# A change to a kernel

A Trainium2 kernel in raw Bass. Each change is traced through the code before it is run; then its result is given, and at the end why.

## The inputs

From the reference program:

~~~python
kernel_name = 'mk_adj_ffn_d4_adj_256_5ec9c3'
~~~

The reference program's inputs, by name, type and shape:

~~~text
x: float32 [1024, 256]
adj: int32 [1024, 1024]
L0_gnn_neigh: float32 [1024, 256]
L0_gnn_edge_emb: float32 [100000, 32]
L0_gnn_Wx1: float32 [256, 32]
L0_gnn_bx1: float32 [32]
L0_gnn_Wx2: float32 [32, 32]
L0_gnn_bx2: float32 [32]
L0_gnn_Wn1: float32 [256, 32]
L0_gnn_bn1: float32 [32]
L0_gnn_Wn2: float32 [32, 32]
L0_gnn_bn2: float32 [32]
L0_gnn_We: float32 [32, 32]
L0_gnn_be: float32 [32]
L0_gnn_Wv: float32 [256, 128]
L0_gnn_bv: float32 [128]
L0_gnn_Wfe: float32 [32, 128]
L0_gnn_bfe: float32 [128]
L0_gnn_Wfx: float32 [256, 128]
L0_gnn_bfx: float32 [128]
L0_ffn_gate_w: float32 [256, 16]
L0_ffn_gate_b: float32 [16]
L0_ffn_w1: float32 [16, 256, 512]
L0_ffn_b1: float32 [16, 512]
L0_ffn_w2: float32 [16, 512, 256]
L0_ffn_b2: float32 [16, 256]
L0_ffn_gamma: float32 [256]
L0_ffn_beta: float32 [256]
L1_gnn_W: float32 [256, 256]
L1_gnn_a_src: float32 [4, 64]
L1_gnn_a_dst: float32 [4, 64]
L1_ffn_gate_w: float32 [256, 8]
L1_ffn_gate_b: float32 [8]
L1_ffn_W1: float32 [8, 256, 512]
L1_ffn_b1: float32 [8, 512]
L1_ffn_W2: float32 [8, 512, 256]
L1_ffn_b2: float32 [8, 256]
L2_gnn_w1: float32 [256, 256]
L2_gnn_w2: float32 [256, 256]
L2_gnn_w3: float32 [256, 256]
L2_gnn_bias: float32 [256]
L2_ffn_Wr: float32 [256, 8]
L2_ffn_W1s: float32 [256, 1024]
L2_ffn_b1s: float32 [1024]
L2_ffn_W2s: float32 [1024, 256]
L2_ffn_b2s: float32 [256]
L2_ffn_W1p: float32 [8, 256, 1024]
L2_ffn_b1p: float32 [8, 1024]
L2_ffn_W2p: float32 [8, 1024, 256]
L2_ffn_b2p: float32 [8, 256]
L3_gnn_W: float32 [256, 256]
L3_gnn_a: float32 [512, 1]
L3_gnn_wtrans: float32 [512, 256]
L3_ffn_gate_w: float32 [256, 16]
L3_ffn_gate_b: float32 [16]
L3_ffn_w1: float32 [16, 256, 512]
L3_ffn_w2: float32 [16, 256, 512]
L3_ffn_w3: float32 [16, 512, 256]
~~~

## The kernel

This version passes the check below. Parts that the changes do not touch are left out, as marked.

~~~python
import concourse.bass as bass
from concourse import mybir
from contextlib import ExitStack
P = 128
N = 1024
NT = N // P
D = 256
DC = D // P
EPS = 1e-5
MASKED = -1e30
UN_NARROW, UN_WIDE = 4, 2
HEAD = 2
def build(nc, A, out):
    F32, BF16, I32, U32 = mybir.dt.float32, mybir.dt.bfloat16, mybir.dt.int32, mybir.dt.uint32
    F32R = mybir.dt.float32r
    ALU, ACT, AX = mybir.AluOpType, mybir.ActivationFunctionType, mybir.AxisListType
    def max_tiles(experts):
        return (2 * N + experts * (P - 1)) // P
    def loop_tiles(experts, un):
        return -(-max_tiles(experts) // un) * un
    SLOTS = max(loop_tiles(16, UN_NARROW), loop_tiles(8, UN_WIDE)) * P
    xn_rows = nc.dram_tensor("xn_rows", [N, D], F32, kind="Internal").ap()
    OWN = 2 * N
    y_rows = nc.dram_tensor("y_rows", [OWN + SLOTS, D], F32, kind="Internal").ap()
    top = ExitStack()
    with top:
        def keep(name, shape, dt=F32):
            return top.enter_context(nc.sbuf_tensor(name, shape, dt))
        x = keep("x", [P, NT, D])
        xn = keep("xn", [P, NT, D + 1])
        xnT = keep("xnT", [P, DC, N])
        neg = keep("neg", [P, NT, N])
# ... lines 33 to 42 stand in the diff
        power = keep("power", [P, NT, 1])
        wts = keep("wts", [P, 2, NT])
        etab = keep("etab", [1, 32], I32)
        more = keep("more", [1, 1], I32)
        table = keep("table", [P, 32 + UN_NARROW], U32)
        dest = keep("dest", [P, 32], U32)
# ... lines 49 to 55 stand in the diff
        sems = []
        class Phase:
            def __init__(self, name, side="left"):
                self.name, self.side, self.ctx = name, side, ExitStack()
            def __enter__(self):
                return self
            def sb(self, name, shape, dt=F32):
                return self.ctx.enter_context(nc.sbuf_tensor(f"{self.name}_{name}", shape, dt, side=self.side))
# ... lines 64 to 74 left out
            def link(ins):
                count[0] += 1
                ins.then_inc(sem, 1)
                eng.wait_ge(sem, count[0])
            return link
        def bc(ap, shape):
            return ap.to_broadcast(shape)
# ... lines 82 to 88 left out
        def norm_vector(dve, link, var_ready, rstd_ready, xn_ready):
# ... lines 90 to 96 left out
            for t in range(NT):
                nc.vector.tensor_scalar(xn[:, t, 0:D], x[:, t, :], mean_var[:, t, 0:1], rstd[:, t, :],
                                        ALU.subtract, ALU.mult).then_inc(xn_ready, 1)
        def rouse(ps, count):
            for n in range(count):
                nc.tensor.matmul(ps, ones_b[:, :], ones_b[:, :], start=True, stop=True)
        def norm_tensor(pe, tps, xn_ready, tp_ready, xnT_ready, idle=0):
            rouse(tps[1][:, 0, :], idle)
# ... lines 105 to 116 left out
        class RowNorm:
# ... lines 118 to 133 left out
            def norm(self, dve, t):
                dve.wait_ge(self.rstd_ready, t + 1)
                nc.vector.tensor_scalar(xn[:, t, 0:D], x[:, t, :], mean_var[:, t, 0:1], rstd[:, t, :],
                                        ALU.subtract, ALU.mult).then_inc(self.xn_ready, 1)
            def turn(self, pe, t):
                n = len(self.tp)
                pe.wait_ge(self.xn_ready, t + 1)
                if t >= n:
                    pe.wait_ge(self.xnT_ready, t - n + 1)
                for c in range(DC):
                    ins = nc.tensor.transpose(self.tp[t % n][:, c, :], xn[:, t, c * P:(c + 1) * P], ident[:, :])
                ins.then_inc(self.turned, 1)
            def place(self, act, t):
# ... lines 147 to 149 left out
        class Front(RowNorm):
# ... lines 151 to 159 left out
            def load(self, sp):
                sp.dma_start(self.gw[:, :, :], A[self.gw_name].rearrange("(c p) n -> p c n", p=P)).then_inc(self.loaded, 16)
                if self.gb_name:
                    sp.dma_start(self.gb[:, :], A[self.gb_name].unsqueeze(0).to_broadcast([P, self.E]))\
# ... lines 164 to 191 left out
        class WeightedSum:
            def __init__(self, ph, room):
                K = 2
                self.K = K
                self.yg = [room[t % len(room)][:, t // len(room) * K * D:(t // len(room) + 1) * K * D]
# ... lines 197 to 199 left out
            def load(self, sp):
                y_v = y_rows[0:self.K * N, :].rearrange("(k t p) d -> p t k d", p=P, t=NT)
                for t in range(NT):
                    sp.dma_start(self.yg[t], y_v[:, t, :, :]).then_inc(self.loaded[t], 16)
            def add(self, dve, link, t, acc, base):
                dve.wait_ge(self.loaded[t], 16)
                link(nc.vector.scalar_tensor_tensor(out=acc, in0=self.yg[t][:, 0, :], scalar=wts[:, 0, t:t + 1],
                                                    in1=base, op0=ALU.mult, op1=ALU.add))
                nc.vector.scalar_tensor_tensor(out=acc, in0=self.yg[t][:, 1, :], scalar=wts[:, 1, t:t + 1],
                                               in1=acc, op0=ALU.mult, op1=ALU.add).then_inc(self.ready, 1)
        class LastLayer:
            base = x
# ... lines 212 to 236 left out
        class Handover:
            base = x
            def vector_early(self, dve):
                pass
            def attach(self, ph, sums, pT, pY, pH):
                self.sums, self.linked = sums, ph.sem("sums_linked")
                self.spare = pY[0][:, 0:P]
                self.norm = RowNorm(ph, [q[:, :, :] for q in pT])
            def rows(self, dve, link):
# ... lines 246 to 255 left out
        def constants_gpsimd(pool, iota_i, iota_pi, made):
            link = linker(pool, made)
            link(nc.gpsimd.iota(iota_pi[:, :], pattern=[[1, 1]], base=0, channel_multiplier=1))
            link(nc.gpsimd.iota(iota_i[:, :], pattern=[[1, P]], base=0, channel_multiplier=0))
            link(nc.gpsimd.memset(ident[:, :], 0.0))
            link(nc.gpsimd.affine_select(out=ident[:, :], in_=ident[:, :], compare_op=ALU.not_equal, fill=1.0,
                                         base=0, pattern=[[-1, P]], channel_multiplier=1))
            link(nc.gpsimd.memset(before_b[:, :], 1.0))
            link(nc.gpsimd.affine_select(out=before_b[:, :], in_=before_b[:, :], compare_op=ALU.is_gt, fill=0.0,
                                         base=0, pattern=[[1, P]], channel_multiplier=-1))
        def constants_vector(dve, link, iota_i, iota_pi, lane_i, turn_i, made, roused):
            nc.vector.memset(ones_b[:, :], 1.0).then_inc(roused, 1)
            nc.vector.memset(table[:, :], 0)
            nc.vector.memset(power[:, :, :], -0.5).then_inc(roused, 1)
            nc.vector.memset(xn[:, :, D:D + 1], 1.0)
            dve.wait_ge(made, 2)
            nc.vector.tensor_copy(iota_p[:, :], iota_pi[:, :])
            for un in (UN_NARROW, UN_WIDE):
                nc.vector.tensor_scalar(lane_i[un][:, :], iota_i[:, 0:32], un - 1, None, ALU.bitwise_and)
# ... lines 275 to 293 stand in the diff
            g = [ph.sb(f"g{n}", [P, N]) for n in range(4)]
            t2 = [ph.sb(f"t2{n}", [P, N]) for n in range(4)]
            lm = [ph.sb(f"lm{n}", [P, N]) for n in range(2)]
            pT = [ph.sb(f"pT{n}", [P, NT, P]) for n in range(2)]
            small = ph.sb("small", [P, 4, units])
# ... lines 299 to 310 left out
            def _(dve):
                link = linker(dve, vec_done)
                def mask(u):
# ... lines 314 to 318 left out
                    nc.vector.tensor_tensor_reduce(
                        out=g[u % 4][:, :], in0=rows(u), in1=neg[:, u // heads, :], scale=1.0, scalar=-3e38,
# ... lines 321 to 346 left out
            def _(pool):
                link = linker(pool, pool_done)
                for u in range(units):
                    c = slice(u, u + 1)
                    pool.wait_ge(maxed, u + 1)
                    link(nc.gpsimd.tensor_scalar(bent[:, c], gm[:, c], -slope, rest[:, c], ALU.mult, ALU.add))
                    link(nc.gpsimd.tensor_scalar(b1[:, c], gm[:, c], -1.0, bent[:, c], ALU.mult,
                                                 ALU.max if lowest(u) else ALU.min))
                    nc.gpsimd.tensor_tensor(b2[:, c], b1[:, c], rest[:, c], ALU.subtract).then_inc(biased, 1)
# ... lines 356 to 391 left out
            def _(pe):
                if "tensor" in extra:
                    extra["tensor"](pe)
                def turn(u):
                    pe.wait_ge(shifted, u + 1)
                    for hf in range(2):
                        if u >= deep:
                            pe.wait_ge(exped, 2 * (u - deep) + hf + 1)
                        for c in range(hf * NT // 2, (hf + 1) * NT // 2):
                            ins = nc.tensor.transpose(tp[u % deep][:, c, :], lm[u % 2][:, c * P:(c + 1) * P],
                                                      ident[:, :])
                        ins.then_inc(turned, 1)
                def weigh(u):
                    k, part = divmod(u, group)
                    if k >= 2 and part == 0:
                        pe.wait_ge(finished, k - 1)
                    for c in range(NT):
                        if c % (NT // 2) == 0:
                            pe.wait_ge(exped, 2 * u + c // (NT // 2) + 1)
                        ins = nc.tensor.matmul(o[k % 2][:, part, 0:width], pT[u % 2][:, c, :], values(u, c),
# ... lines 412 to 428 left out
        def attend(block, ph, front, heads, slope, lowest, rows, rest, values, width, finish, scores, done, free=0,
                   settle=None, more=(), group=1):
# ... lines 431 to 512 left out
        def graph0(gate_of):
            HID, OUT, ED = 32, 128, 32
            with Phase("g0") as ph:
# ... lines 516 to 521 left out
                with Phase("p0") as pp:
# ... lines 523 to 665 left out
                    def _(dve):
# ... lines 667 to 679 left out
                        nc.vector.tensor_copy(wer[:, :, :], bc(we[:, :].unsqueeze(1), [HID, 2, HID])).then_inc(repeated, 1)
# ... lines 681 to 729 left out
        class BeforeGraph1(Handover):
            H, DH, SLOPE = 4, 64, 0.2
            base = xn
            def __init__(self, ph):
                H, DH = self.H, self.DH
# ... lines 735 to 745 left out
                self.columns, self.valued = ph.sem("columns"), ph.sem("valued")
# ... lines 747 to 758 left out
            def prefetch(self, sp):
# ... lines 760 to 762 left out
                for dst, name in ((self.gamma, "L0_ffn_gamma"), (self.beta, "L0_ffn_beta")):
                    sp.dma_start(dst[:, :], A[name].unsqueeze(0).to_broadcast([P, D])).then_inc(self.post_loaded, 16)
# ... lines 765 to 795 left out
            def project(self, pe, t):
                H = self.H
# ... lines 798 to 805 left out
                ins.then_inc(self.columns, 1)
# ... lines 807 to 814 left out
            def scalar(self, act):
                H, DH, SLOPE = self.H, self.DH, self.SLOPE
                nc.scalar.activation(spent[:, :], power[:, 0, :], ACT.Exp)
                def keep(t):
                    act.wait_ge(self.columns, t + 1)
                    nc.scalar.activation(self.dst[:, :, t * P:(t + 1) * P], self.pd[t % 2][:, :, :], ACT.Copy)\
                        .then_inc(self.columns_kept, 1)
                    act.wait_ge(self.valued, t + 1)
                    nc.scalar.activation(self.rest[:, t, :], self.pv[t % 2][:, D:D + H], ACT.Copy, scale=1.0 - SLOPE)
                    nc.scalar.activation(self.V[:, t, :, 0:DH], self.pv[t % 2][:, 0:D].rearrange("p (h d) -> p h d", h=H),
                                         ACT.Copy).then_inc(self.values_kept, 1)
# ... lines 826 to 830 left out
            def vector_early(self, dve):
                H, DH = self.H, self.DH
# ... lines 833 to 835 left out
                for k in range(2):
                    part = slice(k * DH, (k + 1) * DH)
# ... lines 838 to 841 left out
            def vector(self, dve):
# ... lines 843 to 846 left out
                nc.vector.tensor_copy(self.wab[:, :, :, :], bc(self.pw[:, :, :, 1:2], [P, DC, H, P])).then_inc(self.spread, 1)
# ... lines 848 to 855 left out
                def raised(t):
# ... lines 857 to 860 left out
                    nc.vector.scalar_tensor_tensor(out=x[:, t, :], in0=z, scalar=self.p_rstd[:, t:t + 1], in1=x[:, t, :],
                                                   op0=ALU.mult, op1=ALU.add).then_inc(self.x_ready, 1)
# ... lines 863 to 874 left out
        def graph1(before, gate_of):
            H, DH, SLOPE = before.H, before.DH, before.SLOPE
            rest, dst, V = before.rest, before.dst, before.V
            with Phase("g1") as ph:
                r, part = ph.sb("r", [P, NT, H, 1]), [ph.sb(f"part{n}", [P, H, DH]) for n in range(2)]
# ... lines 880 to 891 left out
        def graph2(gate_of, own_weights):
            KINDS = 3
            with Phase("g2") as ph:
# ... lines 895 to 904 left out
                loaded, vd, mm, split = ph.sem("loaded"), ph.sem("vd"), ph.sem("mm"), ph.sem("split")
# ... lines 906 to 915 left out
                def _(sp):
# ... lines 917 to 919 left out
                    sp.dma_start(bias[:, :], A["L2_gnn_bias"].unsqueeze(0).to_broadcast([P, D])).then_inc(loaded, 16)
# ... lines 921 to 931 left out
                def _(pe):
                    norm_tensor(pe, tps, xn_ready, tp_ready, xnT_ready, 56)
                    pe.wait_ge(loaded, 16 * (KINDS + 1))
                    for t in range(NT):
# ... lines 936 to 942 left out
                        ins.then_inc(mm, 1)
# ... lines 944 to 978 left out
                def _(dve):
# ... lines 980 to 984 left out
                    def take(t):
                        dve.wait_ge(mm, t + 1)
                        if t >= 2:
                            dve.wait_ge(rounded, t - 1)
                        nc.vector.tensor_scalar(first12[t % 2][:, :, :].bitcast(I32),
                                                psh[t % 2][:, 0:KINDS, :].bitcast(I32),
                                                -(1 << 12), None, ALU.bitwise_and).then_inc(cut, 1)
                        dve.wait_ge(cut, t + 1)
                        nc.vector.tensor_tensor(low[:, t, :, :], psh[t % 2][:, 0:KINDS, :], first12[t % 2][:, :, :],
                                                ALU.subtract).then_inc(split, 1)
# ... lines 995 to 1021 left out
        class BeforeGraph3(Handover):
            EARLY = NT // 2
            def __init__(self, ph, room):
                self.V = room
                self.projected, self.placed = ph.sem("projected"), ph.sem("placed")
# ... lines 1027 to 1035 left out
                self.columns, self.owns, self.kept = ph.sem("columns"), ph.sem("owns"), ph.sem("dst_kept")
# ... lines 1037 to 1050 left out
            def tensor(self, pe):
# ... lines 1052 to 1060 left out
                for t in range(NT + 1):
                    if t < NT:
                        self.norm.turn(pe, t)
                    if t >= 1:
# ... lines 1065 to 1069 left out
                        if t % (NT // 2) == 0:
                            ins.then_inc(self.columns, 1)
# ... lines 1072 to 1078 left out
                        if t - 1 < self.EARLY:
                            if t >= 3:
                                pe.wait_ge(self.placed, t - 2)
# ... lines 1082 to 1089 left out
            def scalar(self, act):
                nc.scalar.activation(spent[:, :], power[:, 0, :], ACT.Exp)
                for t in range(NT + 1):
                    if t < NT:
                        self.norm.place(act, t)
                    if t == NT // 2 + 1:
                        self.keep(act, 0)
                    if t == NT:
                        self.keep(act, 1)
                    if 1 <= t <= self.EARLY:
                        act.wait_ge(self.projected, t)
                        self.keep_values(self.pv[(t - 1) % 2].rearrange("p (k d) -> p k d", k=2), t - 1).then_inc(self.placed, 1)
# ... lines 1102 to 1104 left out
            def keep(self, act, hf):
                act.wait_ge(self.columns, hf + 1)
                ps, q = self.half(hf)
                nc.scalar.activation(self.dst[:, 0, q], ps, ACT.Copy).then_inc(self.kept, 1)
            def vector(self, dve):
# ... lines 1110 to 1115 left out
                nc.vector.tensor_copy(self.wab[:, :, :], bc(self.wa[:, :, 1:2], [P, DC, P])).then_inc(self.spread, 1)
                nc.vector.memset(self.V[:, :, 0, D:D + 1], 1.0)
                nc.vector.memset(self.V[:, :, 1, D:D + 1], -1.0)
                self.rows(dve, link)
                for hf in range(2):
                    dve.wait_ge(self.kept, hf + 1)
                    q = slice(hf * 512, (hf + 1) * 512)
                    nc.vector.tensor_scalar(self.dst[:, 1, q], self.dst[:, 0, q], -1.0, None, ALU.mult)
                dve.wait_ge(self.owns, 1)
                for sign in range(2):
                    nc.vector.tensor_scalar(self.rest[:, :, sign], self.pq, (SLOPE - 1.0) if sign else (1.0 - SLOPE),
                                            None, ALU.mult)
        def graph3(before, gate_of):
            SLOPE = 0.2
            rest, dst, V = before.rest, before.dst, before.V
            with Phase("g3") as ph:
# ... lines 1132 to 1141 left out
                def place(act):
# ... lines 1143 to 1149 left out
                def finish(u, dve, link, o, gm):
                    t, sign = divmod(u, 2)
                    link(nc.vector.reciprocal(r[:, u:u + 1], o[:, 0, D:D + 1]))
                    if not sign:
                        return nc.vector.tensor_scalar(up[:, t % 2, :], o[:, 0, 0:D], r[:, u:u + 1], None, ALU.mult)
                    return nc.vector.scalar_tensor_tensor(out=z[:, t % 2, :], in0=o[:, 0, 0:D], scalar=r[:, u:u + 1],
                                                          in1=up[:, t % 2, :], op0=ALU.mult, op1=ALU.add)
# ... lines 1157 to 1176 left out
                attend(block, ph, front, 2, SLOPE, lambda u: u % 2 == 1, lambda u: dst[:, u % 2, :],
# ... lines 1178 to 1180 left out
                       more={"tensor": project, "scalar_early": place, "scalar_step": scalar_step,
                             "scalar_end": lambda act: exp_step(NT - 1, act), "vector_step": vector_step,
                             "vector_end": lambda dve, link: elu(NT - 1, dve, link)})
        def gate(ph, L, E, all_probs, un, function, spare, room, dense):
            UN = un
# ... lines 1186 to 1221 stand in the diff
            on_tiles, weighted = ph.sem("on_tiles"), ph.sem("weighted")
# ... lines 1223 to 1234 stand in the diff
                pe.wait_ge(weighted, 1)
                pe.wait_ge(on_slots, 1)
                for q in range(2 * NT):
                    ins = nc.tensor.matmul(pst[:, :, :], on_slot[:, q, :], token[:, q, :, :],
# ... lines 1239 to 1245 stand in the diff
                nc.scalar.activation(den[:, 0, :], den[:, 0, :], ACT.Exp).then_inc(exped, 1)
            def scalar_column(act):
                act.wait_ge(on_tiles, 1)
                nc.scalar.activation(token[:, :, 1, :], on_tile[:, :, :], ACT.Copy, scale=iota_p[:, :]).then_inc(weighted, 1)
                nc.scalar.activation(spent[:, :], power[:, 0, :], function)
            def pool_part(pool):
                pool.wait_ge(slots_known, 1)
                for q in range(POOL_SLOTS):
                    ins = nc.gpsimd.tensor_scalar(on_slot[:, q, :], iota_row[:, :], slot_f[:, q:q + 1], None, ALU.is_equal)
                ins.then_inc(on_slots, 1)
            links = []
# ... lines 1257 to 1336 stand in the diff
                else:
                    link(nc.vector.tensor_scalar(den[:, 1, :], den[:, 0, :], 1.0, None, ALU.add))
                link(nc.vector.reciprocal(wts[:, 0, :], den[:, 1, :]))
# ... lines 1340 to 1352 stand in the diff
                self.E, self.name, self.pT = E, name, pT
                self.rows, self.turned_rows = ph.sb("dense", [P, NT, E]), ph.sb("denseT", [E, N])
                self.b2 = ph.sb("b2", [E, D])
                self.ready, self.turned, self.kept = ph.sem("dense_ready"), ph.sem("dense_turned"), ph.sem("dense_kept")
                self.loaded, self.summed, self.added = ph.sem("b2_loaded"), ph.sem("bias_summed"), ph.sem("bias_added")
            def load(self, sp):
                sp.dma_start(self.b2[:, :], A[self.name][0:self.E, :]).then_inc(self.loaded, 16)
            def turn(self, pe):
                pe.wait_ge(self.ready, 1)
                for t in range(NT):
                    n, part = divmod(t, DC)
                    if n >= 2 and part == 0:
                        pe.wait_ge(self.kept, n - 1)
                    ins = nc.tensor.transpose(self.pT[n % 2][0:self.E, part, :], self.rows[:, t, :], ident[:, :])
                    if part == DC - 1:
                        ins.then_inc(self.turned, 1)
                pe.wait_ge(self.kept, NT // DC)
            def keep(self, act):
                for n in range(NT // DC):
                    act.wait_ge(self.turned, n + 1)
                    nc.scalar.activation(self.turned_rows[:, n * DC * P:(n + 1) * DC * P].rearrange("e (c q) -> e c q", c=DC),
                                         self.pT[n % 2][0:self.E, :, :], ACT.Copy).then_inc(self.kept, 1)
# ... lines 1375 to 1387 left out
        class OwnTiles:
# ... lines 1389 to 1435 left out
            def split_weights(self, dve):
                dve.wait_ge(self.w_rounded, 1)
                nc.vector.tensor_tensor(self.w2_lo[:, :], w2_own[:, :], self.w2_hi[:, :].bitcast(F32), ALU.subtract)\
                    .then_inc(self.w_split, 1)
            def split_hidden(self, dve, k):
                m = k % 2
                dve.wait_ge(self.rounded, k + 1)
                nc.vector.tensor_tensor(self.h_lo[m][:, :, :], self.hT[m], self.h_hi[m][:, :, :].bitcast(F32), ALU.subtract)\
# ... lines 1444 to 1450 left out
        def experts(L, E, F, kind, all_probs, own_loaded, w1_name, w2_name, b2_name, after):
            UN = un = UN_WIDE if own_loaded else UN_NARROW
            T = loop_tiles(E, UN)
            FC = F // P
# ... lines 1455 to 1457 left out
            LEAST = 2 * N // P // UN
            LAG = UN + (2 if own_loaded else 1)
            with Phase(f"r{L}") as pr, Phase(f"e{L}") as ph:
# ... lines 1461 to 1463 left out
                room = [h[:, :, :].rearrange("p f q -> p (f q)") for h in (pT if own_loaded else pH)]
                biases = SecondBiases(pr, E, b2_name, pT) if b2_name else None
                gate_tensor, gate_scalar, gate_vector, gate_pool, tiles_known, rows_known = \
                    gate(pr, L, E, all_probs, un, function, None if own_loaded else pY[1][:, 0:P], room, biases)
# ... lines 1468 to 1471 left out
                idx = [ph.sb(f"idx{n}", [P, 1], U32) for n in range(UN)]
                to = [ph.sb(f"to{n}", [P, 1], U32) for n in range(UN)]
# ... lines 1474 to 1495 left out
                def loop(eng, step):
                    eng.wait_ge(tiles_known, 1)
                    further = eng.value_load(more[0:1, 0:1], min_val=LEAST - HEAD, max_val=T // UN - HEAD)
                    for i in range(HEAD):
                        for b in range(UN):
                            step(i, b)
                    with eng.Fori(HEAD, T // UN) as i:
                        with eng.If(i < further + HEAD):
                            for b in range(UN):
                                step(i, b)
                    return further + (HEAD - 1)
                own = OwnTiles(ph, FC, function, pH, pY, hT, h_hi, h_lo, w2_hi[1], w2_lo[1], ys, own_loaded) if own_loaded else None
# ... lines 1508 to 1512 left out
                def _(sp):
# ... lines 1514 to 1518 left out
                    if biases:
                        biases.load(sp)
                    after.prefetch(sp)
                    def step(i, b):
# ... lines 1523 to 1540 left out
                    loop(sp, step)
# ... lines 1542 to 1545 left out
                def _(pool):
# ... lines 1547 to 1562 left out
                    def step(i, b):
# ... lines 1564 to 1567 left out
                    last = loop(pool, step)
# ... lines 1569 to 1574 left out
                def _(pe):
                    def turn(i, b):
                        t = UN * i + b
                        pe.wait_ge(xs_loaded[b], 16 * (i + 1))
                        if not early(i, b, 2):
                            pe.wait_ge(xsT_ready, t - 1)
                        for c in range(DC):
                            ins = nc.tensor.transpose(pT[b % 2][:, c, :], xs[b][:, c * P:(c + 1) * P], ident[:, :])
                        ins.then_inc(turned, 1)
# ... lines 1584 to 1595 left out
                    def fall(i, b):
# ... lines 1597 to 1599 left out
                        if own and early(i, b, UN):
                            pe.wait_ge(own.kept, NT - 1 + b)
# ... lines 1602 to 1609 left out
                    def step(i, b):
                        turn(i, b)
                        if own and early(i, b, UN):
                            own.clear(pe, b)
                        if not early(i, b, 1):
                            rise(*before(i, b, 1))
                        if own and early(i, b, 2) and b == 1:
                            own.fall(pe, NT - 1)
# ... lines 1618 to 1620 left out
                    if own:
                        for k in range(NT):
                            own.rise(pe, k)
                            if k == 0:
                                ranks(pe)
                            if k > 0:
                                own.fall(pe, k - 1)
                            if k == 4:
                                table_of_pairs(pe)
# ... lines 1630 to 1642 stand in the diff
                def _(act):
                    def step(i, b):
                        t = UN * i + b
                        act.wait_ge(w2_loaded[b], 16 * (i + 2))
                        if own and early(i, b, UN):
                            act.wait_ge(own.fallen, NT - 1 + b)
                            act.wait_ge(own.split, NT - 1 + b)
# ... lines 1650 to 1670 left out
                    if own:
                        own.round_weights(act)
                        for k in range(NT):
                            own.activate(act, k)
                            if k == 2:
# ... lines 1676 to 1684 stand in the diff
                    def copy(i, b):
                        t = UN * i + b
                        dve.wait_ge(turned, t + 1)
                        if not early(i, b, 2):
                            dve.wait_ge(h_summed, t - 1)
                        nc.vector.tensor_copy(xsT[b % 2][:, :, :], pT[b % 2][:, :, :]).then_inc(xsT_ready, 1)
                        next_rows(b, t + UN)
                    def next_rows(b, r):
                        nc.vector.tensor_copy(idx[b][:, :], table[:, bass.ds(r, 1)]).then_inc(idx_ready, 1)
                    def product(i, b):
# ... lines 1695 to 1698 left out
                        nc.vector.tensor_tensor(hT[b % 2], sg[b % 2][:, :, :], pH[b % 2][:, FC:2 * FC, :],
                                                ALU.mult).then_inc(h_ready, 1)
                    def split_w2(i, b):
                        dve.wait_ge(w2_rounded, UN * i + b + 1)
                        nc.vector.tensor_tensor(w2_lo[b % 2][:, :], w2[b][:, :], w2_hi[b % 2][:, :].bitcast(F32),
                                                ALU.subtract).then_inc(w2_split, 1)
                    def split_h(i, b):
                        dve.wait_ge(h_rounded, UN * i + b + 1)
                        nc.vector.tensor_tensor(h_lo[b % 2][:, :, :], hT[b % 2], h_hi[b % 2][:, :, :].bitcast(F32),
                                                ALU.subtract).then_inc(h_split, 1)
                    def end(i, b):
# ... lines 1710 to 1713 left out
                        nc.vector.tensor_copy(to[b][:, :], dest[:, bass.ds(t, 1)])
                        nc.vector.tensor_copy(ys[b][:, :], pY[b % 2][:, :]).then_inc(y_ready, 1)
                    def step(i, b):
# ... lines 1717 to 1722 left out
                        if own and early(i, b, 2) and b == 1:
                            own.end(dve, NT - 1)
                        if not early(i, b, 2):
                            end(*before(i, b, 2))
                    def first_rows(dve):
# ... lines 1728 to 1745 stand in the diff
                    split_w2(last, UN - 1)
                    if kind == "silu":
                        product(last, UN - 1)
                    split_h(last, UN - 1)
                    end(last, UN - 2)
                    end(last, UN - 1)
                    if biases:
                        biases.add(dve, after.base)
                    after.vector(dve)
        def ffn(L, E, F, kind, after, b2=True, all_probs=False, own_loaded=None):
# ... lines 1756 to 1768 left out
        with Phase("own", "right") as po:
# ... lines 1770 to 1772 left out
            own_weights = [(w1_own[:, :], A["w1_2"][8, :, :]), (w2_own[:, :], A["w2_2"][8, :, :]),
                           (b2_own[:, :], A["b2_2"][8, :].unsqueeze(0).to_broadcast([P, D]))]
# ... lines 1775 to 1782 left out
def _arrays(inputs):
# ... lines 1784 to 1786 left out
    def rows(w):
# ... lines 1788 to 1802 left out
    out["w1_0"] = np.concatenate([rows(a("L0_ffn_w1")), cols(a("L0_ffn_b1"))], 2)
    out["w2_0"], out["b2_0"] = rows(a("L0_ffn_w2")), a("L0_ffn_b2")
    out["w1_1"] = np.concatenate([rows(a("L1_ffn_W1")), cols(a("L1_ffn_b1"))], 2)
    out["w2_1"], out["b2_1"] = rows(a("L1_ffn_W2")), a("L1_ffn_b2")
    w1 = np.concatenate([a("L2_ffn_W1p"), a("L2_ffn_W1s")[None]])
    w2 = np.concatenate([a("L2_ffn_W2p"), a("L2_ffn_W2s")[None]])
    out["w1_2"] = np.concatenate([rows(w1), cols(np.concatenate([a("L2_ffn_b1p"), a("L2_ffn_b1s")[None]]))], 2)
    out["w2_2"], out["b2_2"] = rows(w2), np.concatenate([a("L2_ffn_b2p"), a("L2_ffn_b2s")[None]])
    out["w1_3"] = np.concatenate([rows(a("L3_ffn_w1")), rows(a("L3_ffn_w2"))], 2)
    out["w2_3"] = rows(a("L3_ffn_w3"))
    return {n: np.ascontiguousarray(v) for n, v in out.items()}
def kernel(**inputs):
# ... lines 1815 to 1821 left out
    out = nc.dram_tensor("out", [N, D], mybir.dt.float32, kind="ExternalOutput").ap()
# ... lines 1823 to 1825 left out
~~~

## The check

Each version is built for the chip and then run in the instruction-level simulator with its race detector on. The run must end, and the outputs must be finite and agree with the reference within bounds. A version can fail by a data race, a semaphore race, a deadlock, NaN or inf, wrong values, a read of memory that it has not written, or a refusal by the build. The simulator fills memory that was never written with NaN and refuses most reads of bytes that still belong to an earlier tile. The race detector takes semaphore waits and drains, with what follows from them, as order. Queue order serves between TensorE's matmuls and transposes, except in the row-tile case below; on another engine it does not order a compute instruction's write after an earlier compute instruction's read, whatever the distance. It also counts as data races, when nothing orders them, two engines on one PSUM bank and 32-partition quadrant, reads included; two matmuls from different row tiles of one tiling mode into one bank and quadrant; and two Pool instructions in which different Q7 cores both read or both write the same 16 partitions, the cores being counted from each operand's start partition. A wait on an engine's compute instruction covers its earlier compute instructions. Most reads of SBUF or PSUM bytes last written under another tensor's name are refused, padding included.

## Change 1, to the kernel above

~~~diff
--- before.py
+++ after.py
@@ -33,10 +33,12 @@
         ident = keep("ident", [P, P])
         ones_b = keep("ones_b", [P, P], BF16)
         before_b = keep("before_b", [P, P], BF16)
-        iota_128 = keep("iota_128", [P, NT])
-        iota_uns, lane_rows, turn_rows, part_rows = ({un: keep(f"{name}{un}", [P, 32]) for un in (UN_NARROW, UN_WIDE)}
-                                                     for name in ("iota_un", "lane_row", "turn_row", "part_row"))
-        before_e = keep("before_e", [P, 16, 16])
+        iota_uns, lane_rows, turn_rows = ({un: keep(f"{name}{un}", [P, 32]) for un in (UN_NARROW, UN_WIDE)}
+                                          for name in ("iota_un", "lane_row", "turn_row"))
+        part_rows = {un: keep(f"part_row{un}", [P, 32], BF16) for un in (UN_NARROW, UN_WIDE)}
+        iota_b = keep("iota_b", [P, P], BF16)
+        CODE = NT
+        code_row = keep("code_row", [P, 2 * NT, 32], BF16)
         stats = keep("stats", [P, NT, 6])
         mean_var = keep("mean_var", [P, NT, 2])
         rstd = keep("rstd", [P, NT, 1])
@@ -49,7 +51,6 @@
         own = keep("own", [P, 32])
         iota_row = keep("iota_row", [P, P])
         iota_p, spent = keep("iota_p", [P, 1]), keep("spent", [P, 1])
-        token_row, side_row = keep("token_row", [P, 2, NT]), keep("side_row", [P, 2, NT])
         lg = keep("lg", [P, NT, 16])
         v8 = keep("v8", [P, NT, 8])
         i8 = keep("i8", [P, NT, 8], U32)
@@ -275,19 +276,16 @@
                 nc.vector.tensor_scalar(turn_i[un][:, :], iota_i[:, 0:32], un.bit_length() - 1, None,
                                         ALU.logical_shift_right)
             link(nc.vector.tensor_copy(iota_row[:, :], iota_i[:, :]))
-            for k in range(2):
-                nc.vector.tensor_scalar(token_row[:, k, :], iota_row[:, 0:NT], float(P), None, ALU.mult)
-                nc.vector.memset(side_row[:, k, :], float((k + 1) * N))
-            link(nc.vector.tensor_scalar(own[:, :], iota_row[:, 0:32], float(P), float(OWN), ALU.mult, ALU.add))
+            nc.vector.tensor_copy(iota_b[:, :], iota_row[:, :])
+            nc.vector.tensor_scalar(code_row[:, :, :], bc(iota_row[:, 0:2 * NT].unsqueeze(2), [P, 2 * NT, 32]),
+                                    float(CODE), None, ALU.add)
+            link(nc.vector.tensor_scalar(own[:, :], iota_row[:, 0:32], float(P), float(OWN + CODE * P), ALU.mult, ALU.add))
             nc.vector.tensor_scalar(own[:, :], own[:, :], iota_p[:, :], None, ALU.add)
-            nc.vector.tensor_scalar(iota_128[:, :], iota_row[:, 0:NT], float(P), None, ALU.mult)
             for un in (UN_NARROW, UN_WIDE):
                 nc.vector.tensor_copy(lane_rows[un][:, :], lane_i[un][:, :])
                 nc.vector.tensor_copy(turn_rows[un][:, :], turn_i[un][:, :])
                 nc.vector.tensor_scalar(part_rows[un][:, :], iota_row[:, 0:32], 1.0 / un, None, ALU.mult)
                 nc.vector.tensor_scalar(iota_uns[un][:, :], iota_row[:, 0:32], float(un), None, ALU.mult)
-            nc.vector.tensor_tensor(before_e[:, :, :], bc(iota_row[:, 0:16].unsqueeze(1), [P, 16, 16]),
-                                    bc(iota_row[:, 0:16].unsqueeze(2), [P, 16, 16]), ALU.is_lt)
         def attention(block, ph, heads, slope, lowest, rows, rest, values, width, finish,
                       scores=None, extra=(), group=1):
             units = NT * heads
@@ -1186,36 +1184,33 @@
             iota_un, lane_row, turn_row, part_row = iota_uns[UN], lane_rows[UN], turn_rows[UN], part_rows[UN]
             R = loop_tiles(E, UN)
             ez = ph.sb("ez", [P, NT, E])
-            oh = ph.sb("oh", [P, 2, NT, E])
-            both = ph.sb("both", [P, NT, E], BF16)
-            over = ph.sb("over", [P, E, NT])
-            tiles = ph.sb("tiles", [P, E])
-            prev = ph.sb("prev", [P, E, E])
+            oh = ph.sb("oh", [P, 2, NT, E], BF16)
+            both = ph.sb("both", [P, NT + 1, E], BF16)
+            filled, tiles = ph.sb("filled", [P, E], U32), ph.sb("tiles", [P, E], U32)
             base = ph.sb("base", [P, E])
             upto = ph.sb("upto", [P, E])
-            nth, start = ph.sb("nth", [P, 2, NT, E]), ph.sb("start", [P, 2, NT, E])
+            place_in = ph.sb("place_in", [P, NT, E])
+            nth = ph.sb("nth", [P, 2, NT, E])
             pos = ph.sb("pos", [P, 2, NT], U32)
-            posf = ph.sb("posf", [P, 2, NT])
-            startf = ph.sb("startf", [P, 2, NT])
-            slot_i, tile_i = ph.sb("slot_i", [P, 2 * NT], U32), ph.sb("tile_i", [P, 2 * NT], U32)
+            slot_i, tile_i = ph.sb("slot_i", [P, 2 * NT], U32), ph.sb("tile_i", [P, 2 * NT, 1], U32)
             slot_f = ph.sb("slot_f", [P, 2 * NT])
-            POOL_SLOTS = 6
-            tile_f = ph.sb("tile_f", [P, 2 * NT, 1])
+            POOL_SLOTS = 4
             on_slot = ph.sb("on_slot", [P, 2 * NT, P], BF16)
-            on_tile = ph.sb("on_tile", [P, 2 * NT, R])
-            token = ph.sb("token", [P, 2 * NT, 3, R], BF16)
-            side, row_f, none = (ph.sb(n, [P, R]) for n in ("side", "row_f", "none"))
+            on_tile = ph.sb("on_tile", [P, 2 * NT, R], BF16)
+            token = ph.sb("token", [P, 2 * NT, 2, R], BF16)
+            row = ph.sb("row", [P, R], U32)
+            none = ph.sb("none", [P, R])
             past = ph.sb("past", [1, R, E])
             et = ph.sb("et", [1, R])
             used = ph.sb("used", [P, R // UN])
             turns = ph.sb("turns", [P, 1])
             edges, above = ph.sb("edges", [P, UN - 1]), ph.sb("above", [P, 2 * NT, UN - 1])
             lane, back = ph.sb("lane", [P, 2 * NT, 1]), ph.sb("back", [P, 1])
-            place, packed = ph.sb("place", [P, 2 * NT, 1]), ph.sb("packed", [1, R])
+            place, packed = ph.sb("place", [P, 2 * NT, 1], BF16), ph.sb("packed", [1, R])
             den = ph.sb("den", [P, 3, NT])
-            psr = room[0][:, 0:NT * E].rearrange("p (t e) -> p t e", e=E)
-            psc = room[1][:, 0:E]
-            pst = room[1][:, E:E + 3 * R].rearrange("p (k r) -> p k r", r=R)
+            psr = room[0][:, 0:(NT + 1) * E].rearrange("p (t e) -> p t e", e=E)
+            psc = psr[:, NT, :]
+            pst = room[1][:, 0:2 * R].rearrange("p (k r) -> p k r", r=R)
             vd, mm, exped = ph.sem("vd"), ph.sem("mm"), ph.sem("exped")
             onehot, placed, centred = ph.sem("onehot"), ph.sem("placed"), ph.sem("centred")
             slots_known, on_slots = ph.sem("slots_known"), ph.sem("on_slots")
@@ -1223,12 +1218,10 @@
             tiles_known, rows_known = ph.sem("tiles_known"), ph.sem("rows_known")
             def tensor_ranks(pe):
                 pe.wait_ge(onehot, 1)
-                for t in range(NT):
-                    for q in range(t + 1):
-                        nc.tensor.matmul(psr[:, t, :], (before_b if q == t else ones_b)[:, :], both[:, q, :],
-                                         start=(q == 0), stop=(q == t))
-                for q in range(NT):
-                    ins = nc.tensor.matmul(psc[:, :], ones_b[:, :], both[:, q, :], start=(q == 0), stop=(q == NT - 1))
+                nc.tensor.matmul(psr, before_b[:, :], both[:, :, :], start=True, stop=False)
+                for behind in range(1, NT + 1):
+                    ins = nc.tensor.matmul(psr[:, behind:, :], ones_b[:, :], both[:, 0:NT + 1 - behind, :],
+                                           start=False, stop=(behind == NT))
                 ins.then_inc(mm, 1)
             def tensor_table(pe):
                 pe.wait_ge(placed, 1)
@@ -1239,7 +1232,7 @@
                                            start=(q == 0), stop=(q == 2 * NT - 1))
                 ins.then_inc(mm, 1)
                 if spare is not None:
-                    rouse(spare, 72)
+                    rouse(spare, 56)
             def scalar_exps(act):
                 act.wait_ge(centred, 1)
                 nc.scalar.activation(ez[:, :, :], ez[:, :, :], ACT.Exp)
@@ -1257,80 +1250,74 @@
             def vector_onehots(dve):
                 links.append(linker(dve, vd))
                 link = links[0]
+                nc.vector.memset(both[:, NT, :], 0.0)
                 for k in range(2):
                     ins = nc.vector.tensor_tensor(oh[:, k, :, :], bc(iota_row[:, 0:E].unsqueeze(1), [P, NT, E]),
                                                   bc(i8[:, :, k:k + 1], [P, NT, E]), ALU.is_equal)
                 link(ins)
-                nc.vector.tensor_tensor(both[:, :, :], oh[:, 0, :, :], oh[:, 1, :, :], ALU.add).then_inc(onehot, 1)
+                nc.vector.tensor_tensor(both[:, 0:NT, :], oh[:, 0, :, :], oh[:, 1, :, :], ALU.add).then_inc(onehot, 1)
                 nc.vector.tensor_tensor(ez[:, :, :], lg[:, :, 0:E], bc(v8[:, :, 0:1], [P, NT, E]), ALU.subtract)
                 nc.vector.tensor_tensor(den[:, 0, :], v8[:, :, 1], v8[:, :, 0], ALU.subtract).then_inc(centred, 1)
             def vector_slots(dve):
                 link = links[0]
                 dve.wait_ge(mm, 1)
+                link(nc.vector.tensor_scalar(filled[:, :], psc, float(P - 1), None, ALU.add))
+                link(nc.vector.tensor_scalar(tiles[:, :], filled[:, :], P.bit_length() - 1, None, ALU.logical_shift_right))
+                link(nc.vector.tensor_tensor_scan(upto[:, :], tiles[:, :], bc(iota_row[:, 0:1], [P, E]), 0.0, ALU.add, ALU.max))
+                nc.vector.tensor_scalar(used[:, :], iota_un[:, 0:R // UN], upto[:, E - 1:E], None, ALU.is_lt)
+                link(nc.vector.tensor_tensor(base[:, :], upto[:, :], tiles[:, :], ALU.subtract))
+                nc.vector.tensor_reduce(turns[:, :], used[:, :], AX.X, ALU.add)
+                link(nc.vector.scalar_tensor_tensor(out=place_in[:, :, :], in0=bc(base[:, :].unsqueeze(1), [P, NT, E]),
+                                                    scalar=float(P), in1=psr[:, 0:NT, :], op0=ALU.mult, op1=ALU.add))
+                nc.vector.tensor_scalar(back[:, :], turns[:, :], -1.0, 1.0 / UN, ALU.mult, ALU.add)
+                nc.vector.tensor_scalar(edges[:, :], iota_row[:, 1:UN], turns[:, :], None, ALU.mult)
                 for k in range(2):
-                    ins = nc.vector.tensor_tensor(nth[:, k, :, :], oh[:, k, :, :], psr[:, :, :], ALU.mult)
+                    ins = nc.vector.tensor_tensor(nth[:, k, :, :], oh[:, k, :, :], place_in[:, :, :], ALU.mult)
                 link(ins)
-                link(nc.vector.tensor_reduce(posf[:, :, :], nth[:, :, :, :], AX.X, ALU.add))
-                link(nc.vector.tensor_copy(pos[:, :, :], posf[:, :, :]))
+                with nc.allow_low_precision(reason="whole numbers under 4096"):
+                    link(nc.vector.tensor_reduce(pos[:, :, :], nth[:, :, :, :], AX.X, ALU.add))
                 pairs = pos[:, :, :].rearrange("p k t -> p (k t)")
-                link(nc.vector.tensor_scalar(slot_i[:, :], pairs, P - 1, None, ALU.bitwise_and))
+                nc.vector.tensor_scalar(slot_i[:, :], pairs, P - 1, None, ALU.bitwise_and)
+                link(nc.vector.tensor_scalar(tile_i[:, :, 0], pairs, P.bit_length() - 1, None, ALU.logical_shift_right))
                 nc.vector.tensor_copy(slot_f[:, :], slot_i[:, :]).then_inc(slots_known, 1)
-                nc.vector.tensor_scalar(tile_i[:, :], pairs, P.bit_length() - 1, None, ALU.logical_shift_right)
             def vector_tiles(dve):
                 link = links[0]
-                link(nc.vector.tensor_tensor(over[:, :, :], bc(psc.unsqueeze(2), [P, E, NT]),
-                                             bc(iota_128[:, :].unsqueeze(1), [P, E, NT]), ALU.is_gt))
-                link(nc.vector.tensor_reduce(tiles[:, :], over[:, :, :], AX.X, ALU.add))
-                link(nc.vector.tensor_tensor_scan(upto[:, :], tiles[:, :], bc(iota_un[:, 0:1], [P, E]), 0.0, ALU.add, ALU.max))
-                link(nc.vector.tensor_tensor(base[:, :], upto[:, :], tiles[:, :], ALU.subtract))
-                for k in range(2):
-                    ins = nc.vector.tensor_tensor(start[:, k, :, :], oh[:, k, :, :], bc(base[:, :].unsqueeze(1), [P, NT, E]),
-                                                  ALU.mult)
-                link(ins)
-                nc.vector.tensor_scalar(used[:, :], iota_un[:, 0:R // UN], upto[:, E - 1:E], None, ALU.is_lt)
-                link(nc.vector.tensor_reduce(startf[:, :, :], start[:, :, :, :], AX.X, ALU.add))
-                nc.vector.tensor_tensor(tile_f[:, :, 0], startf[:, :, :].rearrange("p k t -> p (k t)"), tile_i[:, :], ALU.add)
-                link(nc.vector.tensor_reduce(turns[:, :], used[:, :], AX.X, ALU.add))
-                nc.vector.tensor_scalar(back[:, :], turns[:, :], -1.0, 1.0 / UN, ALU.mult, ALU.add)
-                link(nc.vector.tensor_scalar(edges[:, :], iota_row[:, 1:UN], turns[:, :], None, ALU.mult))
-                link(nc.vector.tensor_tensor(above[:, :, :], bc(tile_f[:, :, :], [P, 2 * NT, UN - 1]),
+                link(nc.vector.tensor_tensor(above[:, :, :], bc(tile_i[:, :, :], [P, 2 * NT, UN - 1]),
                                              bc(edges[:, :].unsqueeze(1), [P, 2 * NT, UN - 1]), ALU.is_ge))
                 link(nc.vector.tensor_reduce(lane[:, :, 0], above[:, :, :], AX.X, ALU.add))
                 link(nc.vector.scalar_tensor_tensor(out=place[:, :, 0], in0=lane[:, :, 0], scalar=back[:, :],
-                                                    in1=tile_f[:, :, 0], op0=ALU.mult, op1=ALU.add))
+                                                    in1=tile_i[:, :, 0], op0=ALU.mult, op1=ALU.add))
             def vector_columns(dve):
                 link = links[0]
                 nc.vector.tensor_tensor(on_tile[:, :, :], bc(part_row[:, 0:R].unsqueeze(1), [P, 2 * NT, R]),
                                         bc(place[:, :, :], [P, 2 * NT, R]), ALU.is_equal).then_inc(on_tiles, 1)
                 dve.wait_ge(on_tiles, 1)
-                for row, n in ((token_row, 0), (side_row, 2)):
-                    nc.vector.tensor_tensor(token[:, :, n, :], on_tile[:, :, :],
-                                                  bc(row[:, :, :].rearrange("p k t -> p (k t)").unsqueeze(2), [P, 2 * NT, R]),
-                                                  ALU.mult)
-                nc.vector.tensor_tensor(on_slot[:, POOL_SLOTS:, :], bc(iota_row[:, :].unsqueeze(1), [P, 2 * NT - POOL_SLOTS, P]),
-                                        bc(slot_f[:, POOL_SLOTS:].unsqueeze(2), [P, 2 * NT - POOL_SLOTS, P]), ALU.is_equal)\
-                    .then_inc(placed, 1)
+                nc.vector.tensor_tensor(token[:, :, 0, :], on_tile[:, :, :], code_row[:, :, 0:R], ALU.mult)
+                for q in range(POOL_SLOTS, 2 * NT):
+                    ins = nc.vector.tensor_scalar(on_slot[:, q, :], iota_b[:, :], slot_f[:, q:q + 1], None, ALU.is_equal)
+                ins.then_inc(placed, 1)
                 link(nc.vector.scalar_tensor_tensor(out=packed[:, :], in0=lane_row[0:1, 0:R], scalar=turns[0:1, :],
                                                     in1=turn_row[0:1, 0:R], op0=ALU.mult, op1=ALU.add))
-                link(nc.vector.tensor_tensor(past[:, :, :], bc(upto[0:1, :].unsqueeze(1), [1, R, E]),
-                                             bc(packed[:, :].unsqueeze(2), [1, R, E]), ALU.is_le))
+                nc.vector.tensor_tensor(past[:, :, :], bc(upto[0:1, :].unsqueeze(1), [1, R, E]),
+                                        bc(packed[:, :].unsqueeze(2), [1, R, E]), ALU.is_le)
+            def vector_rows(dve):
+                link = links[0]
+                dve.wait_ge(mm, 2)
+                link(nc.vector.tensor_copy(none[:, :], pst[:, 1, :]))
+                link(nc.vector.scalar_tensor_tensor(out=row[:, :], in0=pst[:, 0, :], scalar=float(P), in1=none[:, :],
+                                                    op0=ALU.mult, op1=ALU.add))
+                nc.vector.tensor_scalar(table[:, 0:R], row[:, :], N - 1, None, ALU.bitwise_and).then_inc(rows_known, 1)
+            def vector_experts(dve):
+                link = links[0]
                 link(nc.vector.tensor_reduce(et[:, :], past[:, :, :], AX.X, ALU.add))
                 nc.vector.tensor_scalar(etab[0:1, 0:R], et[:, :], float(E - 1), None, ALU.min)
                 nc.vector.tensor_scalar(more[:, :], turns[0:1, :], float(-HEAD), None, ALU.add).then_inc(tiles_known, 1)
-            def vector_rows(dve):
-                link = links[0]
-                dve.wait_ge(mm, 2)
-                nc.vector.tensor_copy(side[:, :], pst[:, 2, :])
-                nc.vector.tensor_copy(row_f[:, :], pst[:, 1, :])
-                link(nc.vector.tensor_copy(none[:, :], pst[:, 0, :]))
-                nc.vector.tensor_tensor(table[:, 0:R], none[:, :], row_f[:, :], ALU.add).then_inc(rows_known, 1)
             def vector_dest(dve):
                 link = linker(dve, ph.sem("dest_linked"))
-                nc.vector.tensor_scalar(row_f[:, :], side[:, :], -float(N), 0.0, ALU.add, ALU.max)
-                link(nc.vector.scalar_tensor_tensor(out=none[:, :], in0=side[:, :], scalar=0.0, in1=own[:, 0:R],
+                link(nc.vector.scalar_tensor_tensor(out=none[:, :], in0=row[:, :], scalar=0.0, in1=own[:, 0:R],
                                                     op0=ALU.is_equal, op1=ALU.mult))
-                link(nc.vector.tensor_tensor(row_f[:, :], row_f[:, :], none[:, :], ALU.add))
-                nc.vector.tensor_tensor(dest[:, 0:R], row_f[:, :], table[:, 0:R], ALU.add)
+                nc.vector.scalar_tensor_tensor(out=dest[:, 0:R], in0=row[:, :], scalar=-float(CODE * P), in1=none[:, :],
+                                               op0=ALU.add, op1=ALU.add)
                 dve.wait_ge(exped, 1)
                 if all_probs:
                     link(nc.vector.tensor_reduce(den[:, 1, :], ez[:, :, :], AX.X, ALU.add))
@@ -1340,13 +1327,13 @@
                 link(nc.vector.tensor_tensor(wts[:, 1, :], den[:, 0, :], wts[:, 0, :], ALU.mult))
                 if dense:
                     for k in range(2):
-                        ins = nc.vector.tensor_tensor(oh[:, k, :, :], oh[:, k, :, :], bc(wts[:, k, :].unsqueeze(2), [P, NT, E]),
+                        ins = nc.vector.tensor_tensor(nth[:, k, :, :], oh[:, k, :, :], bc(wts[:, k, :].unsqueeze(2), [P, NT, E]),
                                                       ALU.mult)
                     link(ins)
-                    nc.vector.tensor_tensor(dense.rows[:, :, :], oh[:, 0, :, :], oh[:, 1, :, :], ALU.add)\
+                    nc.vector.tensor_tensor(dense.rows[:, :, :], nth[:, 0, :, :], nth[:, 1, :, :], ALU.add)\
                         .then_inc(dense.ready, 1)
             return ((tensor_ranks, tensor_table), (scalar_exps, scalar_column),
-                    (vector_onehots, vector_slots, vector_tiles, vector_columns, vector_rows, vector_dest),
+                    (vector_onehots, vector_slots, vector_tiles, vector_columns, vector_rows, vector_experts, vector_dest),
                     pool_part, tiles_known, rows_known)
         class SecondBiases:
             def __init__(self, ph, E, name, pT):
@@ -1630,13 +1617,12 @@
                     else:
                         ranks(pe)
                         table_of_pairs(pe)
-                    if biases:
-                        biases.turn(pe)
                     last = loop(pe, step)
                     rise(last, UN - 1)
                     fall(last, UN - 2)
                     fall(last, UN - 1)
                     if biases:
+                        biases.turn(pe)
                         biases.sum(pe)
                     after.tensor(pe)
                 @block.scalar
@@ -1676,9 +1662,9 @@
                                 column(act)
                     else:
                         column(act)
+                    loop(act, step)
                     if biases:
                         biases.keep(act)
-                    loop(act, step)
                     after.scalar(act)
                 @block.vector
                 def _(dve):
@@ -1728,18 +1714,18 @@
                         dve.wait_ge(rows_known, 1)
                         for b in range(UN):
                             next_rows(b, b)
-                    onehots, slots, tiles, columns, rows, destinations = gate_vector
+                    onehots, slots, tiles, columns, rows, experts_known, destinations = gate_vector
                     onehots(dve)
                     if own:
                         for k in range(NT):
-                            for part in {0: [slots, own.split_weights], 1: [tiles], 2: [columns],
+                            for part in {0: [slots, own.split_weights], 1: [tiles], 2: [columns, experts_known],
                                          5: [rows, first_rows, destinations]}.get(k, []):
                                 part(dve)
                             own.split_hidden(dve, k)
                             if k > 0:
                                 own.end(dve, k - 1)
                     else:
-                        for part in (slots, tiles, columns, rows, first_rows, destinations):
+                        for part in (slots, tiles, columns, rows, first_rows, experts_known, destinations):
                             part(dve)
                     after.vector_early(dve)
                     last = loop(dve, step)
~~~

### Trace

1. Hunks in order.
- Constants: `iota_128`, `before_e`, `token_row` and `side_row` go. `part_rows` becomes BF16. `iota_b` [P,128] BF16 and `code_row` [P,16,32] BF16 arrive, and `own` gains `CODE * P` = 1024.
- Gate buffers: `oh` BF16, `both` [P,9,E], `filled`, `tiles`, `row` U32, `place_in`; `psc` moves into `psr`'s PSUM tile and `pst` shrinks to 2R columns.
- `tensor_ranks` becomes nine matmuls. `rouse(spare, 72)` becomes 56.
- DVE parts: `vector_slots` takes the tile prefix sum, `vector_columns` loses a link, and `vector_experts` is split out.
- `dense` scales into `nth`.
- `biases.turn` and `biases.keep` move behind the loops.
- The part schedule gains `experts_known`, in `{2: [columns, experts_known]}` and after `first_rows`.

2. Constants. `link(nc.vector.tensor_copy(iota_row...))` precedes `iota_b`, `code_row` and `own`, so their source is complete. `code_row[q, r]` = q + 8, from 8 to 23, exact in BF16. `part_rows` holds r/4 up to 7.75 or r/2 up to 15.5, also exact. The second `own` write follows the linked first one.

3. Ranks. The first matmul uses `before_b` on all nine blocks with `start=True`: 144 columns for E = 16, below 512. For behind = 1, blocks 1..8 gain ones × both[0..7]; for behind = 4, blocks 4..8 gain both[0..4]; for behind = 8, block 8 gains both[0]. Block t therefore holds the exclusive rank in its own tile plus all earlier tiles. Block 8 has a zeroed own part and receives the full total, which is what `psc = psr[:, NT, :]` needs. The memset of `both[:, NT, :]` precedes the instruction that raises `onehot`, and that increment covers it. There is one `first_mm` for the group, and all later matmuls write columns whose bits it set. The counts are right.

4. `vector_slots`, data. A count of 130 gives `filled` 257 and `tiles` 257 >> 7 = 2, the ceiling. The scan takes the maximum with `iota_row[:, 0:1]` = 0, so it is a prefix sum. `place_in` is base*128 + rank, with a single PSUM input. The product with `oh` and the reduction give a slot number under 4096, exact in fp32; the U32 output stands inside `nc.allow_low_precision`. `& 127` and `>> 7` then yield the slot and the global tile.

5. `vector_slots`, order. `used` is written, then `base` is linked, so the wait covers `used` before `turns` reads it. `turns` precedes the linked `place_in`, so `back` and `edges` read a finished value. `slot_i` precedes the linked `tile_i`, hence `slot_f` is safe. `back` and `edges` are covered by the link on `nth`. Every read-after-write pair has a wait between.

6. `vector_tiles`. `place` = tile − lane*turns + lane/UN; for UN = 4, turns = 7, tile = 15 the lane is 2 and place is 1.5, which equals part_row[6]. Multiples of 1/4 in this range are exact in BF16. All three instructions are linked.

7. `vector_columns` and the table. `token[..., 0, :]` is code × one-hot, and the ACT writes `token[..., 1, :]`, disjoint bytes. DVE fills `on_slot` 4..15, and Pool fills 0..3. The PE waits on `placed`, `weighted` and `on_slots`, so all are complete. `row` = (q+8)*128 + p; for k = 1, t = 2, p = 5 this is 26*128 − 1024 + 1024 + 5 − 0: q = 10, code 18, row 2309. Then 2309 & 1023 = 261 = 2*128 + 5, the token, and 2309 − 1024 = 1285 = 1024 + 261, the destination. An empty slot has row 0, table 0, and dest = own − 1024 = 2048 + 128r + p. The values agree with the old encoding.

8. The last lines of `vector_columns`. `packed` is linked. The next line was `link(nc.vector.tensor_tensor(past...))` and is now a bare `nc.vector.tensor_tensor(past[:, :, :], ...)`, with no increment and no wait. Its reader is the first line of `vector_experts`, `link(nc.vector.tensor_reduce(et[:, :], past[:, :, :], AX.X, ALU.add))`. The link stands on the reader, so its wait comes after the read. What runs between the two depends on the schedule.

9. Schedule without `own`: `(slots, tiles, columns, rows, first_rows, experts_known, destinations)`. Between them `rows` executes `link(nc.vector.tensor_copy(none...))`, whose wait on a later DVE instruction covers `past`. That path closes.

10. Schedule with `own`: trip k = 2 runs `[columns, experts_known]`, then `own.split_hidden(dve, 2)`; `rows` comes only at k = 5. After the `past` write, `vector_experts` executes `link = links[0]`, which emits nothing, and then the reduce. No `wait_ge`, drain or other DVE instruction lies between. The last DVE wait is the one for `packed`, issued before `past`. The Trainium skill's VectorE page says the pipeline flush after a DVE op does not make a same-engine read-after-write safe and that a semaphore removes the stale read. The bytes overlap completely: [1, R, E], with R = 24 for UN_WIDE.

11. Is that path taken? `own = OwnTiles(...) if own_loaded else None`; `own_weights` holds `w1_own` and its fellows from expert 8 of layer 2, and `graph2(gate_of, own_weights)` receives them. The ffn call itself is left out, but `own_loaded` also selects UN_WIDE, and UN_WIDE with 8 experts sits in `SLOTS`. Layer 2's gate takes this path.

12. Moved biases. The PE runs rise(last), fall, fall, then `biases.turn`, whose transposes wait on `ready` (raised in `destinations`, before DVE's loop) and on `kept`. ACT reaches `keep` after its loop, and of what the PE issues after its own loop, ACT's last trip needs only `rise(last)`, which the PE issues earlier. DVE's tail supplies `split_h` before it reaches `biases.add`. No cycle appears. Whether the last `pT` read is covered rests on `rise`, whose wait is left out.

13. `dense` in `nth`: the reduce that last read `nth` was linked, so the overwrite is ordered. `none` is rewritten in `vector_dest` after `row` was linked, also ordered.

14. Weighing. The arithmetic of the new encoding and the PSUM group come out right, and no deadlock is seen. The unordered write and read of `past` in `columns` followed by `experts_known` is met on every run of the layer with own tiles, whatever the timing. The forecast is a data race on SBUF `past`, on VectorE with itself.

Verdict before the run: it fails with a data race (chance of passing: 6 in 100).

### Result

The version failed with a data race.

~~~text
RaceCondition: Single-core race (core 0)
READ(r2_past) without proper synchronization with prior op WRITE(r2_past) which is DVE instruction #1015, but this READ is only synchronized with DVE instructions through #1014.
Prior Instruction I-9865 : DVE TensorTensor wait:S[r2_vd]>=13 out=[dt.float32@r2_past_set:[[192, 1], [1, 192]]] in=[dt.float32@r2_upto_set:[[8, 1], [0, 24], [1, 8]], dt.float32@r2_packed_set:[[24, 1], [1, 24], [0, 8]]] op=AluOpType.is_le 
Current Instruction I-9866 : DVE TensorReduce out=[dt.float32@r2_et_set:[[24, 1], [1, 24]]] in=[dt.float32@r2_past_set:[[192, 1], [8, 24], [1, 8]]] op=AluOpType.add axis=AxisListType.X  update:S[r2_vd]++1
~~~

## Trying a fix

Steps 8 to 10 found this fault. The message's DVE instruction #1015 is the unlinked is_le write of `r2_past`; the TensorReduce into `r2_et` reads it while synchronized only through #1014, the linked `packed`. The [1, 24, 8] shapes are layer 2's. Linking the write supplies the wait for both schedules.

~~~diff
--- before.py
+++ after.py
@@ -1299,6 +1299,6 @@
                 link(nc.vector.scalar_tensor_tensor(out=packed[:, :], in0=lane_row[0:1, 0:R], scalar=turns[0:1, :],
                                                     in1=turn_row[0:1, 0:R], op0=ALU.mult, op1=ALU.add))
-                nc.vector.tensor_tensor(past[:, :, :], bc(upto[0:1, :].unsqueeze(1), [1, R, E]),
-                                        bc(packed[:, :].unsqueeze(2), [1, R, E]), ALU.is_le)
+                link(nc.vector.tensor_tensor(past[:, :, :], bc(upto[0:1, :].unsqueeze(1), [1, R, E]),
+                                             bc(packed[:, :].unsqueeze(2), [1, R, E]), ALU.is_le))
             def vector_rows(dve):
                 link = links[0]
~~~

The link raises `vd` after the write of `past` and makes VectorE wait before the reduce, so the pair is ordered. The linker keeps its own count, and no printed line waits on a fixed value of `vd`. No buffer is added. What remains is a second fault hidden behind the first, likeliest in the moved bias steps, whose neighbouring waits are left out, or in the layer that runs after layer 2. Chance of passing: 85 in 100.

The patched version passed the check.

The pass confirms that the link on the write of `past` orders it before the reduce, and the check finds no second fault behind it; the patched version was not run on a chip. It cures the fault, and gives up one line of the change, the bare write. Without `own`, the waits in `rows` already ordered the pair, so there the link is one wait more than needed. Running `experts_known` after `rows` in trip k = 5 would also put a wait between the write and the reduce and keep the bare write; that version was not run, and left-out lines may bear on it.

## Why change 1 failed

By the Trainium skill's VectorE page, the pipeline flush does not make a read of what the preceding VectorE instruction wrote safe; a semaphore wait between them does. Before the change the link on the `past` write gave it.

On a chip the page calls this order unsafe: the pipeline flush is no visibility fence, and stale reads were measured. A stale `past` would put a wrong expert number into `etab`.

The trace in hindsight. The forecast before the run was right, by the true cause. Steps 8 and 10 decided it.

Step 7 is false in "this is 26*128 − 1024 + 1024 + 5 − 0": that comes to 3333. The right expression is 18*128 + 5 = 2309, which the same sentence then uses, so its conclusions stand.

Step 11 rested on the left-out ffn call. The name `r2_past` gives layer 2, and a read that directly follows the write settles that it takes the own-tiles path, since in the other path `rows` stands between. The pattern of 24 by 8 does not settle it, because `loop_tiles(8, un)` is 24 for UN_NARROW as well. Step 12 rested on the left-out `rise`; the patched version keeps the moved biases and passes, so the check found no fault in that order.

To carry over. When a link is taken off a VectorE write so that a later part's wait can cover it, list what runs between that write and its first reader in every schedule of the parts. A link on the reader itself comes too late.
